# A change to a kernel

A Trainium2 kernel in Tile. Each change is traced through the code before it is run; then its result is given, and at the end why.

## The inputs

From the reference program:

~~~python
kernel_name = 'mk_hybrid_d1_jaxref_r4_fc7ed8'
~~~

The reference program's inputs, by name, type and shape:

~~~text
L0_attn_a_query: float32 [2, 1024, 512]
L0_attn_a_Wq: float32 [512, 512]
L0_attn_a_Wk: float32 [512, 512]
L0_attn_a_Wv: float32 [512, 512]
L0_attn_a_Wout: float32 [512, 512]
L0_attn_a_lambda_q1: float32 [16]
L0_attn_a_lambda_k1: float32 [16]
L0_attn_a_lambda_q2: float32 [16]
L0_attn_a_lambda_k2: float32 [16]
L0_attn_a_rms_weight: float32 [32]
L0_attn_b_ln_w: float32 [512]
L0_attn_b_ln_b: float32 [512]
L0_attn_b_W_in: float32 [512, 1536]
L0_attn_b_b_in: float32 [1536]
L0_attn_b_W_out: float32 [512, 512]
L0_attn_b_b_out: float32 [512]
L0_ffn_router_w: float32 [8, 512]
L0_ffn_down_w: float32 [8, 16, 512]
L0_ffn_up_w: float32 [8, 512, 16]
~~~

## The kernel

This version passes the check below.

~~~python
import math
from contextlib import ExitStack
import numpy as np
import concourse.bass as bass
import concourse.tile as tile
from concourse import mybir
from concourse.masks import make_identity
from concourse._compat import with_exitstack
F32 = mybir.dt.float32
AF = mybir.ActivationFunctionType
ALU = mybir.AluOpType
AX = mybir.AxisListType
PSUM = bass.MemoryType.PSUM
P = 128
NB, T, E = 2, 1024, 512
NT = NB * T
JT = T // P
NTILE = NT // P
EC = E // P
NH, HD = 16, 16
NQ = 4
NE, NI = 8, 16
LAMBDA_INIT = 0.8 - 0.6 * math.exp(-0.3 * 12)
EPS = 1e-5
NEG = -1e30
def constants():
    f = np.float32
    t = np.arange(T, dtype=f)
    def tiled(a):
        return np.ascontiguousarray(a.reshape(JT, P, -1).transpose(1, 0, 2).reshape(P, -1))
    inv = (f(1.0) / np.power(f(10000.0), np.arange(0, HD, 2, dtype=f) / f(HD))).astype(f)
    fr = np.outer(t, inv).astype(f)
    rope_a = np.concatenate([tiled(np.cos(fr)), tiled(np.sin(fr)), tiled(-np.sin(fr))], axis=1).astype(f)
    rot = E // 2
    inv = (f(1.0) / np.power(f(10000.0), np.arange(0, rot, 2, dtype=f) / f(rot))).astype(f)
    fr = (t[:, None] * inv[None, :]).astype(f)
    rope_b = np.concatenate([tiled(np.cos(fr)), tiled(np.sin(fr))], axis=1).astype(f)
    x = np.linspace(0.0, 1.0, T // 2 + 1)
    taps = np.fft.irfft(np.exp(-0.5 * (x / 0.15) ** 2), n=T)
    lag = (128 * np.arange(JT)[None, :, None] + np.arange(P)[None, None, :] - np.arange(P)[:, None, None]) % T
    filt_k = taps[lag].reshape(P, JT * P).astype(f)
    tri = np.tile(np.tril(np.ones((NE, NE), f), -1).reshape(1, -1), (P, 1))
    return {"c_rope_a": rope_a, "c_rope_b": rope_b, "c_filt": filt_k, "c_tri": tri}
@with_exitstack
def hybrid_layer_kernel(ctx: ExitStack, tc: tile.TileContext, i: dict, out: bass.AP):
    nc = tc.nc
    with tc.high_priority():
        nc.scalar.preload_act_table_set("natural_log_exp_and_others")
    const = ctx.enter_context(tc.tile_pool(name="const", bufs=1))
    stat = ctx.enter_context(tc.tile_pool(name="stat", bufs=4))
    x_dram = i["query"].rearrange("b (j p) e -> p (b j) e", p=P)
    out_v = out.rearrange("b (j p) e -> p (b j) e", p=P)
    ident = const.tile([P, P], F32, tag="ident", name="ident")
    make_identity(nc, ident)
    def rsqrt(v, n, key):
        r0 = stat.tile([P, n], F32, tag=f"r0_{n}", name=f"r0_{key}")
        nc.scalar.activation(r0, v, AF.Ln)
        nc.scalar.activation(r0, r0, AF.Exp, scale=-0.5)
        t = stat.tile([P, n], F32, tag=f"rt_{n}", name=f"rt_{key}")
        nc.vector.scalar_tensor_tensor(t, v, -0.5, r0, ALU.mult, ALU.mult)
        nc.vector.tensor_mul(t, t, r0)
        r = stat.tile([P, n], F32, tag=f"rr_{n}", name=f"rr_{key}")
        nc.vector.scalar_tensor_tensor(r, t, 1.5, r0, ALU.add, ALU.mult)
        return r
    def norm_stats(srcs, key):
        n = len(srcs)
        mv = stat.tile([P, n, 2], F32, tag=f"mv_{n}", name=f"mv_{key}")
        for k, s in enumerate(srcs):
            st = stat.tile([P, 6], F32, tag="bnst", name=f"bn_{key}_{k}")
            nc.vector.bn_stats(st, s)
            nc.vector.bn_aggr(mv[:, k, :], st)
        v = stat.tile([P, n], F32, tag=f"var_{n}", name=f"var_{key}")
        nc.vector.tensor_scalar_add(v, mv[:, :, 1], EPS)
        return mv, rsqrt(v, n, key)
    def normalize(dst, src, mv, rstd, k):
        nc.vector.tensor_scalar(
            dst, src, mv[:, k, 0:1], rstd[:, k : k + 1], ALU.subtract, ALU.mult
        )
    PLACE = [4, 5, 6, 7, 3, 2, 1, 0]
    late = ctx.enter_context(ExitStack())
    with ExitStack() as sa:
        keep = sa.enter_context(tc.tile_pool(name="keep", bufs=1))
        a_sb = [keep.tile([P, JT, E], F32, tag=f"a{b}", name=f"a_{b}") for b in range(NB)]
        wrms = keep.tile([P, 1], F32, tag="wrms", name="wrms")
        neg_lam = keep.tile([P, 1], F32, tag="neg_lam", name="neg_lam")
        with ExitStack() as sp:
            early = ExitStack()
            wa = early.enter_context(tc.tile_pool(name="wa", bufs=1, side="right"))
            proj = early.enter_context(tc.tile_pool(name="proj", bufs=2, side="right"))
            big = sp.enter_context(tc.tile_pool(name="big", bufs=1))
            tally = sp.enter_context(tc.tile_pool(name="tally", bufs=2))
            work = sp.enter_context(tc.tile_pool(name="work", bufs=2))
            ps_s = sp.enter_context(tc.tile_pool(name="ps_s", bufs=3, space=PSUM))
            ps_m = sp.enter_context(tc.tile_pool(name="ps_m", bufs=2, space=PSUM))
            def misc(name):
                return ps_m.tile([P, 512], F32, tag="misc", name=name)
            def spare(name):
                return ps_s.tile([P, 2, 512], F32, tag="s", name=name)[:, 0, :]
            xin = {}
            def load_x(n):
                xin[n] = proj.tile([P, E], F32, tag="xin", name=f"xin_{n}", bufs=4)
                nc.sync.dma_start(xin[n], x_dram[:, n, :])
            for n in range(4):
                load_x(n)
            rope_a = wa.tile([P, 3, JT, HD // 2], F32, tag="rope_a", name="rope_a_sb")
            nc.sync.dma_start(rope_a, i["c_rope_a"].rearrange("p (s j f) -> p s j f", s=3, j=JT))
            wqkv = wa.tile([P, EC, NQ, 384], F32, tag="wqkv", name="wqkv")
            for qt in range(NQ):
                for w, name in enumerate(("Wq", "Wk", "Wv")):
                    nc.sync.dma_start(
                        wqkv[:, :, qt, w * P : (w + 1) * P],
                        i[name][:, qt * P : (qt + 1) * P].rearrange("(c p) f -> p c f", p=P),
                    )
                if qt == 0:
                    for n in range(4, JT):
                        load_x(n)
            for k in range(4):
                nc.sync.dma_start(wrms[32 * k : 32 * k + 32, :], i["rms_weight"].rearrange("(p o) -> p o", o=1))
            lam_in = wa.tile([P, 4, HD], F32, tag="lam_in", name="lam_in")
            for k, name in enumerate(("lambda_q1", "lambda_q2", "lambda_k1", "lambda_k2")):
                nc.sync.dma_start(lam_in[:, k, :], i[name].partition_broadcast(P))
            wdr = const.tile([P, EC, P + NE], F32, tag="wdr", name="wdr_sb")
            nc.sync.dma_start(wdr, i["w_dr"].rearrange("(c p) f -> p c f", p=P))
            wup = const.tile([P, E], F32, tag="wup", name="wup_sb")
            nc.sync.dma_start(wup, i["w_up"])
            tri = const.tile([P, NE, NE], F32, tag="tri", name="tri_sb")
            nc.sync.dma_start(tri, i["c_tri"].rearrange("p (e f) -> p e f", e=NE))
            mask = big.tile([P, T], F32, tag="mask", name="mask")
            nc.gpsimd.memset(mask, 0.0)
            nc.gpsimd.affine_select(
                out=mask[:, T - P : T],
                in_=mask[:, T - P : T],
                compare_op=ALU.is_ge,
                fill=NEG,
                base=0,
                pattern=[[-1, P]],
                channel_multiplier=1,
            )
            qkpads = []
            for k in range(2):
                qp = wa.tile([P, 16, 32], F32, tag=f"qkpad{k}", name=f"qkpad{k}")
                nc.gpsimd.memset(qp, 0.0)
                qkpads.append(qp)
            vals = [big.tile([P, JT, P], F32, tag=f"v{k}", name=f"v{k}") for k in range(3)]
            lp = wa.tile([P, 2, HD], F32, tag="lp", name="lp")
            nc.vector.tensor_mul(lp, lam_in[:, 0:2, :], lam_in[:, 2:4, :])
            ls = wa.tile([P, 2], F32, tag="ls", name="ls")
            nc.vector.tensor_reduce(ls, lp, AX.X, ALU.add)
            nc.scalar.activation(ls, ls, AF.Exp)
            nc.vector.scalar_tensor_tensor(
                neg_lam, ls[:, 1:2], LAMBDA_INIT, ls[:, 0:1], ALU.subtract, ALU.subtract
            )
            nc.vector.tensor_scalar_mul(wrms, wrms, 1.0 - LAMBDA_INIT)
            xnT = {}
            def norm(b, g):
                xs = [xin[b * JT + 2 * g + k] for k in range(2)]
                mv, rstd = norm_stats(xs, f"a{b}_{g}")
                for k in range(2):
                    normalize(xs[k], xs[k], mv, rstd, k)
            def spread(b, j, bank):
                if j == 0:
                    xnT[b] = wa.tile([P, EC, T], F32, tag="xnT", name=f"xnT_{b}")
                xt = xin[b * JT + j]
                tp = bank(f"xnTp_{b}_{j}")
                for c in range(EC):
                    nc.tensor.transpose(tp[:, c * P : (c + 1) * P], xt[:, c * P : (c + 1) * P], ident)
                nc.scalar.copy(xnT[b][:, :, j * P : (j + 1) * P], tp.rearrange("p (c q) -> p c q", c=EC))
            qkT = {}
            COS, SIN, NSIN = range(3)
            def project(b, qt, j, bank, lo=0, hi=384):
                pp = bank(f"qkv_{b}_{qt}_{j}_{lo}")
                for c in range(EC):
                    nc.tensor.matmul(
                        pp[:, lo:hi],
                        xnT[b][:, c, j * P : (j + 1) * P],
                        wqkv[:, c, qt, lo:hi],
                        start=(c == 0),
                        stop=(c == EC - 1),
                    )
                if hi == 384:
                    nc.scalar.copy(vals[(b * NQ + qt) % 3][:, j, :], pp[:, 256:384])
                if lo == 256:
                    return
                key = f"{b}_{qt}_{j}"
                raw = proj.tile([P, 16, HD // 2, 2], F32, tag="raw", name=f"raw_{key}")
                nc.scalar.copy(raw, pp[:, 0:256].rearrange("p (g f s) -> p g f s", g=16, s=2))
                cos = rope_a[:, COS, j, None, :, None].to_broadcast([P, 16, HD // 2, 2])
                sin = rope_a[:, SIN, j, None, :].to_broadcast([P, 16, HD // 2])
                nsin = rope_a[:, NSIN, j, None, :].to_broadcast([P, 16, HD // 2])
                rb = proj.tile([P, 16, HD // 2, 2], F32, tag="rb", name=f"rb_{key}")
                nc.gpsimd.tensor_mul(rb[:, :, :, 0], raw[:, :, :, 1], nsin)
                nc.gpsimd.tensor_mul(rb[:, :, :, 1], raw[:, :, :, 0], sin)
                nc.gpsimd.tensor_mul(raw, raw, cos)
                nc.gpsimd.tensor_add(
                    qkpads[j % 2][:, :, 0:HD],
                    raw.rearrange("p g f s -> p g (f s)"),
                    rb.rearrange("p g f s -> p g (f s)"),
                )
            def turn(b, qt, j, bank):
                if j == 0:
                    qkT[b, qt] = big.tile([P, 2, 2, T], F32, tag="qkT", name=f"qkT_{b}_{qt}", bufs=2)
                tp = bank(f"qkTp_{b}_{qt}_{j}")
                qp = qkpads[j % 2]
                for c in range(4):
                    nc.tensor.transpose(
                        tp[:, c * P : (c + 1) * P],
                        qp[:, 4 * c : 4 * c + 4, :].rearrange("p g f -> p (g f)"),
                        ident,
                    )
                nc.scalar.copy(
                    qkT[b, qt][:, :, :, j * P : (j + 1) * P], tp.rearrange("p (s k q) -> p s k q", s=2, k=2)
                )
            PHASES = []
            for h in range(2):
                for e in range(4):
                    PHASES.append([(h, 7 - e, 5 * h + e, 0)] + ([(h, e - 1, 5 * h + e, 1)] if e else []))
            PHASES.insert(4, [(0, 3, 4, 1), (1, 3, 9, 1)])
            NP = len(PHASES)
            units = [(b, qt, blk) for b in range(NB) for qt in range(NQ) for blk in range(2)]
            NU = len(units)
            least, sums = {}, {}
            weights, turned = {}, {}
            held = {}
            def scores(n, ph):
                b, qt, blk = units[n]
                t = qkT[b, qt]
                rows = PHASES[ph]
                if ph == 0:
                    least[n] = tally.tile([P, 10, 2, 2], F32, tag="least", name=f"least_{n}")
                    sums[n] = [
                        tally.tile([P, 10, 2], F32, tag=f"sums{mm}", name=f"sums{mm}_{n}")
                        for mm in range(2)
                    ]
                    nc.gpsimd.memset(sums[n][0], 1.0)
                key = f"{n}_{ph}"
                s = [ps_s.tile([P, T], F32, tag="s", name=f"s{mm}_{key}") for mm in range(2)]
                ps = [
                    work.tile([P, T], F32, tag=f"p{mm}", name=f"p{mm}_{key}", bufs=(4, 2)[mm])
                    for mm in range(2)
                ]
                pieces, spans, at = [], [], 0
                for h, j, e, side in rows:
                    w = P * (j + 1)
                    spans.append((at, w, e, side))
                    for s0 in range(0, w, 512):
                        pieces.append((h, j, at + s0, s0, min(512, w - s0)))
                    at += w
                assert at == T
                for h, j, c0, s0, w in pieces:
                    for mm in range(2):
                        r0 = 64 * h + 32 * mm
                        nc.tensor.matmul(
                            s[mm][:, c0 : c0 + w],
                            t[r0 : r0 + HD, 0, blk, j * P : (j + 1) * P],
                            t[r0 : r0 + HD, 1, blk, s0 : s0 + w],
                            start=True,
                            stop=True,
                        )
                held[n, ph] = s, ps, spans
            def exponentials(n, ph):
                s, ps, spans = held[n, ph]
                for mm in range(2):
                    for c0, w, e, side in spans:
                        low = least[n][:, e, side, mm : mm + 1]
                        sv = s[mm][:, c0 : c0 + w]
                        nc.vector.tensor_tensor_reduce(
                            sv, sv, mask[:, T - w : T], -(HD**-0.5), 3.0e38, ALU.add, ALU.min, low
                        )
                    for c0, w, e, side in spans:
                        low = least[n][:, e, side, mm : mm + 1]
                        sv = s[mm][:, c0 : c0 + w]
                        nc.scalar.activation(
                            ps[mm][:, c0 : c0 + w],
                            sv,
                            AF.Exp,
                            bias=low,
                            scale=-1.0,
                            accum_out=sums[n][mm][:, e, side : side + 1],
                        )
            def join(n, ph):
                _, ps, spans = held.pop((n, ph))
                key = f"{n}_{ph}"
                (e0, i0), (e1, i1) = spans[0][2:], spans[-1][2:]
                if len(spans) == 1:
                    pick = (slice(None), slice(e0, e0 + 1), i0)
                elif e0 == e1:
                    pick = (slice(None), e0, slice(0, 2))
                else:
                    pick = (slice(None), slice(e0, e1 + 1, e1 - e0), 1)
                ratio = tally.tile([P, 2], F32, tag="ratio", name=f"ratio_{key}", bufs=4)
                rv = ratio[:, 0 : len(spans)]
                nc.vector.reciprocal(rv, sums[n][1][pick])
                nc.vector.scalar_tensor_tensor(rv, sums[n][0][pick], neg_lam, rv, ALU.mult, ALU.mult)
                for k, (c0, w, e, side) in enumerate(spans):
                    nc.vector.scalar_tensor_tensor(
                        ps[0][:, c0 : c0 + w],
                        ps[1][:, c0 : c0 + w],
                        ratio[:, k : k + 1],
                        ps[0][:, c0 : c0 + w],
                        ALU.mult,
                        ALU.add,
                    )
                weights[n, ph] = ps[0]
            def transpose(n, ph, half):
                if half == 0:
                    dt = work.tile([P, JT, P], F32, tag="dt", name=f"dt_{n}_{ph}", bufs=7)
                    k = 0
                    for h, j, _, _ in PHASES[ph]:
                        for kk in range(j + 1):
                            turned[n, h, j, kk] = (dt, k)
                            k += 1
                    weights[n, ph] = (weights[n, ph], dt)
                d, dt = weights[n, ph]
                tp = misc(f"dtp_{n}_{ph}_{half}")
                for k in range(4):
                    c0 = 512 * half + k * P
                    nc.tensor.transpose(tp[:, k * P : (k + 1) * P], d[:, c0 : c0 + P], ident)
                nc.scalar.copy(dt[:, 4 * half : 4 * half + 4, :], tp.rearrange("p (k q) -> p k q", k=4))
            def weigh(n, h):
                b, qt, blk = units[n]
                po = misc(f"po_{n}_{h}")
                col = 32 * (2 * blk + h)
                order = [[(7 - g, k) for k in range(8 - g)] + [(g, k) for k in range(g + 1)] for g in range(4)]
                for step in range(JT + 1):
                    for g in range(4):
                        j, k = order[g][step]
                        dt, at = turned[n, h, j, k]
                        c0 = 0 if j >= 4 else P
                        nc.tensor.matmul(
                            po[32 * g : 32 * g + 32, c0 : c0 + P],
                            vals[(b * NQ + qt) % 3][:, k, col : col + 32],
                            dt[:, at, :],
                            start=(k == 0),
                            stop=(k == j),
                            tile_position=(0, 32 * g),
                        )
                oT = work.tile([P, 2 * P], F32, tag="oT", name=f"oT_{n}_{h}")
                nc.scalar.copy(oT, po[:, 0 : 2 * P])
                turned[n, h] = oT
            def finish(n, h):
                key = f"{n}_{h}"
                oT = turned[n, h]
                tp = misc(f"oTp_{key}")
                for k in range(2):
                    nc.tensor.transpose(tp[:, k * P : (k + 1) * P], oT[:, k * P : (k + 1) * P], ident)
                turned[n, h] = tp
            def place(n, h):
                b, qt, blk = units[n]
                key = f"{n}_{h}"
                tp = turned[n, h]
                rec = tally.tile([P, 5, 2], F32, tag="rec", name=f"rec_{key}")
                nc.vector.reciprocal(rec, sums[n][0][:, 5 * h : 5 * h + 5, :])
                col = 32 * (4 * qt + 2 * blk + h)
                for side in range(2):
                    nc.vector.tensor_mul(
                        a_sb[b][:, 4 * side : 4 * side + 4, col : col + 32],
                        tp[:, side * P : (side + 1) * P].rearrange("p (g f) -> p g f", g=4),
                        rec[:, side : side + 4, side, None].to_broadcast([P, 4, 32]),
                    )
            small, large = {}, {}
            def at(which, t, what, *args):
                which.setdefault(t, []).append((what, args))
            def do(which, t):
                for what, args in which.pop(t, ()):
                    what(*args)
            for n in range(NU):
                t = n * NP
                nxt = n // 2 + 1
                if nxt < NB * NQ:
                    b, qt = divmod(nxt, NQ)
                    for k, (t_in, t_turn, t_v) in enumerate(((0, 3, 3), (1, 4, 4), (4, 6, 6), (5, 8, 8))):
                        j = 4 * (n % 2) + k
                        if qt == 0:
                            if j % 2 == 0:
                                for q in range(2):
                                    at(large, t + t_in - 12 + q, load_x, b * JT + j + q)
                                at(large, t + t_in - 4, norm, b, j // 2)
                            at(small, t + t_in - 1, spread, b, j, misc)
                        at(large, t + t_in, project, b, qt, j, misc, 0, 256)
                        at(large, t + t_v, project, b, qt, j, misc, 256, 384)
                        at(small, t + t_turn, turn, b, qt, j, misc)
                for h, (t_sum, t_end) in enumerate(((7, 8), (NP + 2, NP + 3))):
                    at(large, t + t_sum, weigh, n, h)
                    at(small, t + t_end, finish, n, h)
                    at(large, t + t_end, place, n, h)
            ordered = {mybir.EngineType.PE, mybir.EngineType.DVE, mybir.EngineType.Activation}
            with tc.manual_schedule(engines=ordered):
                for j in range(JT):
                    if j % 2 == 0:
                        norm(0, j // 2)
                    spread(0, j, spare)
                for j in range(JT + 1):
                    if j < JT:
                        project(0, 0, j, spare)
                    if j >= 1:
                        turn(0, 0, j - 1, spare)
                for t in range(NU * NP + 4):
                    now, last, old = (divmod(t - k, NP) if 0 <= t - k < NU * NP else None for k in range(3))
                    if now:
                        scores(*now)
                    if old:
                        transpose(*old, 0)
                        transpose(*old, 1)
                    do(small, t)
                    if now:
                        exponentials(*now)
                    if last:
                        join(*last)
                    do(large, t)
                    if t == (NU - 2) * NP:
                        early.close()
                        xpool = late.enter_context(
                            tc.tile_pool(name="xpool", bufs=1, side="right", reuse_waits="tile")
                        )
                        x_sb = xpool.tile([P, NTILE, E], F32, tag="x", name="x_sb")
                        for g in range(4):
                            nc.sync.dma_start(x_sb[:, 4 * g : 4 * g + 4, :], x_dram[:, 4 * g : 4 * g + 4, :])
                        mixw = sa.enter_context(
                            tc.tile_pool(name="mixw", bufs=1, side="right", reuse_waits="tile")
                        )
                        filt = mixw.tile([P, JT, P], F32, tag="filt", name="filt_sb")
                        nc.sync.dma_start(filt, i["c_filt"].rearrange("p (d q) -> p d q", d=JT))
                        wout = mixw.tile([P, EC, E], F32, tag="wout", name="wout_sb")
                        nc.sync.dma_start(wout, i["Wout"].rearrange("(c p) f -> p c f", p=P))
                        for c in range(EC):
                            nc.gpsimd.tensor_scalar_mul(wout[:, c, :], wout[:, c, :], wrms)
                assert not small and not large
        with ExitStack() as sb:
            wb = sb.enter_context(tc.tile_pool(name="wb", bufs=1, reuse_waits="tile"))
            work = sb.enter_context(tc.tile_pool(name="workb", bufs=2, reuse_waits="tile"))
            ps_w = sb.enter_context(tc.tile_pool(name="ps_w", bufs=6, space=PSUM))
            ps_t = sb.enter_context(tc.tile_pool(name="ps_t", bufs=2, space=PSUM))
            def load_b(name, src, shape):
                t = wb.tile(shape, F32, tag=name, name=f"{name}_sb")
                nc.sync.dma_start(t, src)
                return t
            win = wb.tile([P, EC, 3 * E], F32, tag="win", name="win_sb")
            for c in range(EC):
                nc.sync.dma_start(win[:, c, :], i["W_in"][c * P : (c + 1) * P, :])
            lnw = load_b("lnw", i["ln_w"].rearrange("(c p) -> p c", p=P), [P, EC])
            lnb = load_b("lnb", i["ln_b"].rearrange("(c p) -> p c", p=P), [P, EC])
            rope_b = load_b(
                "rope_b", i["c_rope_b"].rearrange("p (s j f) -> p s j f", s=2, j=JT), [P, 2, JT, E // 4]
            )
            wob = load_b("wob", i["W_out"].rearrange("(c p) f -> p c f", p=P), [P, EC, E])
            bias = wb.tile([P, 3 * E], F32, tag="bias", name="bias_sb")
            nc.sync.dma_start(bias, i["b_in"].partition_broadcast(P))
            bout = wb.tile([P, E], F32, tag="bout", name="bout_sb")
            nc.sync.dma_start(bout, i["b_out"].partition_broadcast(P))
            one = wb.tile([P, 1], F32, tag="one", name="one")
            nc.gpsimd.memset(one, 1.0)
            def wide(name):
                return ps_w.tile([P, 512], F32, tag="wide", name=name)
            def w2k(name, tag, bufs=2):
                return work.tile([P, E], F32, tag=tag, name=name, bufs=bufs)
            def transposed(dst, src, key):
                tp = ps_t.tile([P, 512], F32, tag="tp", name=f"tp_{key}")
                for c in range(EC):
                    nc.tensor.transpose(tp[:, c * P : (c + 1) * P], src[:, c * P : (c + 1) * P], ident)
                nc.scalar.copy(dst, tp.rearrange("p (c q) -> p c q", c=EC))
            def moments(n, key):
                st = stat.tile([P, 6], F32, tag="bnst", name=f"bn_{key}")
                nc.vector.bn_stats(st, x_sb[:, n, :])
                mv = stat.tile([P, 2], F32, tag="mv", name=f"mv_{key}")
                nc.vector.bn_aggr(mv, st)
                return mv
            ys, yns, yTs = {}, {}, {}
            def filtered(n):
                b, j = divmod(n, JT)
                y = wide(f"y_{n}")
                for k in range(JT):
                    nc.tensor.matmul(
                        y, filt[:, (j - k) % JT, :], a_sb[b][:, PLACE[k], :], start=(k == 0), stop=(k == JT - 1)
                    )
                sq = w2k(f"sq_{n}", "sq", bufs=1)
                nc.scalar.activation(sq, y, AF.Square)
                ms = stat.tile([P, NH], F32, tag="ms", name=f"ms_{n}")
                nc.vector.tensor_reduce(ms, sq.rearrange("p (h f) -> p h f", h=NH), AX.X, ALU.add)
                nc.vector.tensor_scalar(ms, ms, 1.0 / (2 * HD), EPS, ALU.mult, ALU.add)
                r = rsqrt(ms, NH, f"m{n}")
                yns[n] = w2k(f"yn_{n}", "yn", bufs=1)
                nc.vector.tensor_mul(
                    yns[n].rearrange("p (h f) -> p h f", h=NH),
                    y.rearrange("p (h f) -> p h f", h=NH),
                    r[:, :, None].to_broadcast([P, NH, 2 * HD]),
                )
            def mixed(n):
                yT = work.tile([P, EC, P], F32, tag="yT", name=f"yT_{n}", bufs=1)
                transposed(yT, yns[n], f"y{n}")
                yTs[n] = yT
            def projected(n):
                z = wide(f"z_{n}")
                for c in range(EC):
                    nc.tensor.matmul(z, yTs[n][:, c, :], wout[:, c, :], start=(c == 0), stop=(c == EC - 1))
                nc.vector.tensor_add(x_sb[:, n, :], x_sb[:, n, :], z)
            xTs, acts = {}, {}
            def expert_in(ns, which):
                key = f"f{which}_{ns[0]}"
                g = len(ns)
                mv = stat.tile([P, g, 2], F32, tag=f"mv_{g}", name=f"mv_{key}")
                for k, n in enumerate(ns):
                    st = stat.tile([P, 6], F32, tag="bnst", name=f"bn_{key}_{k}")
                    nc.vector.bn_stats(st, x_sb[:, n, :])
                    nc.vector.bn_aggr(mv[:, k, :], st)
                v = stat.tile([P, g], F32, tag=f"var_{g}", name=f"var_{key}")
                nc.vector.tensor_scalar_add(v, mv[:, :, 1], EPS)
                r = rsqrt(v, g, key)
                for k, n in enumerate(ns):
                    xn = w2k(f"xn_{key}_{k}", "xn")
                    engine = nc.gpsimd if g > 1 and k % 2 else nc.vector
                    engine.tensor_scalar(
                        xn, x_sb[:, n, :], mv[:, k, 0:1], r[:, k : k + 1], ALU.subtract, ALU.mult
                    )
                    xTs[n] = work.tile([P, EC, P], F32, tag="fxT", name=f"xT_{key}_{k}", bufs=4)
                    transposed(xTs[n], xn, f"{key}_{k}")
            def expert_mid(ns, which):
                key = f"f{which}_{ns[0]}"
                g = len(ns)
                sg = work.tile([P, 4, P], F32, tag="sg", name=f"sg_{key}")[:, 0:g, :]
                mx = stat.tile([P, g], F32, tag=f"mx_{g}", name=f"mx_{key}")
                w = stat.tile([P, g, NE], F32, tag=f"gw_{g}", name=f"gw_{key}")
                banks = []
                for k0 in range(0, g, 2):
                    part = ns[k0 : k0 + 2]
                    hr = wide(f"hr_{key}_{k0}")[:, 0 : len(part) * (P + NE)]
                    hr = hr.rearrange("p (k f) -> p k f", k=len(part))
                    for k, n in enumerate(part):
                        xT = xTs.pop(n)
                        for c in range(EC):
                            nc.tensor.matmul(
                                hr[:, k, :], xT[:, c, :], wdr[:, c, :], start=(c == 0), stop=(c == EC - 1)
                            )
                    banks.append((slice(k0, k0 + len(part)), hr[:, :, 0:P], hr[:, :, P : P + NE]))
                for ks, h, logits in banks:
                    nc.vector.tensor_scalar_max(sg[:, ks, :], h, -88.0)
                    nc.vector.tensor_reduce(mx[:, ks], logits, AX.X, ALU.max)
                    nc.vector.tensor_sub(
                        w[:, ks, :], logits, mx[:, ks, None].to_broadcast([P, ks.stop - ks.start, NE])
                    )
                nc.scalar.activation(w, w, AF.Exp)
                nc.scalar.activation(sg, sg, AF.Exp, scale=-1.0)
                nc.scalar.activation(sg, sg, AF.Ln, bias=one)
                nc.scalar.activation(sg, sg, AF.Exp, scale=-1.0)
                sm = stat.tile([P, g], F32, tag=f"sm_{g}", name=f"sm_{key}")
                nc.vector.tensor_reduce(sm, w, AX.X, ALU.add)
                nc.vector.reciprocal(sm, sm)
                nc.vector.tensor_mul(w, w, sm[:, :, None].to_broadcast([P, g, NE]))
                other = w[:, :, None, :].to_broadcast([P, g, NE, NE])
                own = w[:, :, :, None].to_broadcast([P, g, NE, NE])
                both = work.tile([P, 2, 4, NE, NE], F32, tag="xn", name=f"ranks_{key}")
                gt, eq = both[:, 0, 0:g], both[:, 1, 0:g]
                nc.vector.tensor_tensor(gt, other, own, ALU.is_gt)
                nc.vector.tensor_tensor(eq, other, own, ALU.is_equal)
                nc.vector.tensor_mul(eq, eq, tri[:, None, :, :].to_broadcast([P, g, NE, NE]))
                nc.vector.tensor_add(gt, gt, eq)
                rank = stat.tile([P, g, NE], F32, tag=f"rank_{g}", name=f"rank_{key}")
                nc.vector.tensor_reduce(rank, gt, AX.X, ALU.add)
                gate = stat.tile([P, g, NE], F32, tag=f"gate_{g}", name=f"gate_{key}")
                nc.vector.scalar_tensor_tensor(gate, rank, 1.5, w, ALU.is_lt, ALU.mult)
                for ks, h, _ in banks:
                    nc.vector.tensor_mul(sg[:, ks, :], sg[:, ks, :], h)
                sgv = sg.rearrange("p k (e f) -> p k e f", e=NE)
                nc.vector.tensor_mul(sgv, sgv, gate[:, :, :, None].to_broadcast([P, g, NE, NI]))
                acts[key] = sg
            def expert_out(ns, which):
                key = f"f{which}_{ns[0]}"
                g = len(ns)
                sg = acts.pop(key)
                tp = ps_t.tile([P, 4, P], F32, tag="tp", name=f"atp_{key}")[:, 0:g, :]
                for k in range(g):
                    nc.tensor.transpose(tp[:, k, :], sg[:, k, :], ident)
                aT = work.tile([P, 4, P], F32, tag="aT", name=f"aT_{key}", bufs=1)[:, 0:g, :]
                nc.scalar.copy(aT, tp)
                for k, n in enumerate(ns):
                    po = wide(f"po_{key}_{k}")
                    nc.tensor.matmul(po, aT[:, k, :], wup, start=True, stop=True)
                    nc.vector.tensor_add(x_sb[:, n, :], x_sb[:, n, :], po)
                    if which == 1:
                        nc.sync.dma_start(out_v[:, n, :], x_sb[:, n, :])
            def prepare():
                lnb_w = work.tile([P, EC, P], F32, tag="hT", name="lnb_w", bufs=1)
                nc.vector.tensor_copy(lnb_w, lnb[:, :, None].to_broadcast([P, EC, P]))
                for s in range(3):
                    pb = wide(f"pbias_{s}")
                    for c in range(EC):
                        nc.tensor.matmul(
                            pb, lnb_w[:, c, :], win[:, c, s * E : (s + 1) * E], start=(c == 0), stop=(c == EC - 1)
                        )
                    nc.vector.tensor_add(bias[:, s * E : (s + 1) * E], bias[:, s * E : (s + 1) * E], pb)
                for c in range(EC):
                    nc.gpsimd.tensor_scalar_mul(win[:, c, :], win[:, c, :], lnw[:, c : c + 1])
            hTs, qkvs, QTs, acc, wss = {}, {}, {}, {}, {}
            def attn_in(n):
                key = f"b{n}"
                mv = moments(n, key)
                v = stat.tile([P, 2], F32, tag="var_b", name=f"var_{key}")
                nc.vector.tensor_scalar_add(v[:, 0:1], mv[:, 1:2], EPS)
                nc.vector.tensor_scalar(v[:, 1:2], mv[:, 1:2], 1.0 + EPS, EPS * EPS, ALU.mult, ALU.add)
                r = rsqrt(v, 2, key)
                hn = w2k(f"hn_{key}", "hn", bufs=1)
                nc.vector.tensor_scalar(hn, x_sb[:, n, :], mv[:, 0:1], r[:, 1:2], ALU.subtract, ALU.mult)
                hTs[n] = work.tile([P, EC, P], F32, tag="hT", name=f"hT_{key}", bufs=1)
                transposed(hTs[n], hn, key)
                xb = w2k(f"xb_{key}", "xn")
                nc.gpsimd.tensor_scalar(xb, x_sb[:, n, :], mv[:, 0:1], r[:, 0:1], ALU.subtract, ALU.mult)
                nc.gpsimd.tensor_add(xb, xb, bout)
                nc.gpsimd.tensor_add(x_sb[:, n, :], x_sb[:, n, :], xb)
            def rope(t, j, key):
                left = t[:, 0 : E // 2].rearrange("p (f s) -> p f s", s=2)
                cos = rope_b[:, 0, j, :, None].to_broadcast([P, E // 4, 2])
                sin = rope_b[:, 1, j, :]
                ra = work.tile([P, E // 4, 2], F32, tag="ra", name=f"ra_{key}")
                rb = work.tile([P, E // 4, 2], F32, tag="rb", name=f"rb_{key}")
                nc.vector.tensor_mul(ra, left, cos)
                nc.vector.scalar_tensor_tensor(rb[:, :, 0], left[:, :, 1], -1.0, sin, ALU.mult, ALU.mult)
                nc.gpsimd.tensor_mul(rb[:, :, 1], left[:, :, 0], sin)
                nc.gpsimd.tensor_add(left, ra, rb)
            def attn_qkv(n, s):
                b, j = divmod(n, JT)
                key = f"{'qkv'[s]}{n}"
                pq = wide(f"pq_{key}")
                for c in range(EC):
                    nc.tensor.matmul(
                        pq, hTs[n][:, c, :], win[:, c, s * E : (s + 1) * E], start=(c == 0), stop=(c == EC - 1)
                    )
                t = qkvs[n, s] = w2k(f"qkv_{key}", f"qkv{s}", bufs=1 + (s < 2))
                nc.vector.tensor_add(t, pq, bias[:, s * E : (s + 1) * E])
                if s < 2:
                    rope(t, j, key)
                if s == 1:
                    n2 = stat.tile([P, 1], F32, tag="n2", name=f"n2_{n}")
                    sq = w2k(f"ksq_{n}", "sq", bufs=1)
                    nc.scalar.activation(sq, t, AF.Square, accum_out=n2)
                    qkvs[n, "rn"] = rsqrt(n2, 1, f"n{n}")
                if s == 2:
                    nc.gpsimd.tensor_mul(t, t, qkvs[n, 1])
                    rn = qkvs[n, "rn"]
                    if j == 0:
                        acc[b] = work.tile([P, E], F32, tag="acc", name=f"acc_{b}", bufs=1)
                        nc.vector.tensor_scalar_mul(acc[b], t, rn)
                    else:
                        nc.vector.scalar_tensor_tensor(acc[b], t, rn, acc[b], ALU.mult, ALU.add)
            def attn_q(n):
                QTs[n] = work.tile([P, EC, P], F32, tag="QT", name=f"QT_{n}", bufs=10)
                transposed(QTs[n], qkvs[n, 0], f"q{n}")
            def attn_sum(b):
                pc = wide(f"pc_{b}")
                for c in range(EC):
                    nc.tensor.matmul(pc[:, c : c + 1], acc[b][:, c * P : (c + 1) * P], one, start=True, stop=True)
                col = stat.tile([P, EC], F32, tag="acol", name=f"acol_{b}")
                nc.vector.tensor_copy(col, pc[:, 0:EC])
                wss[b] = work.tile([P, EC, E], F32, tag="ws", name=f"ws_{b}", bufs=1)
                for c in range(EC):
                    nc.vector.tensor_scalar_mul(wss[b][:, c, :], wob[:, c, :], col[:, c : c + 1])
            def attn_out(n):
                py = wide(f"py_{n}")
                for c in range(EC):
                    nc.tensor.matmul(py, QTs[n][:, c, :], wss[n // JT][:, c, :], start=(c == 0), stop=(c == EC - 1))
                nc.vector.tensor_add(x_sb[:, n, :], x_sb[:, n, :], py)
            with tc.manual_schedule(engines={mybir.EngineType.PE}):
                group = [[4 * g + k for k in range(4)] for g in range(4)]
                for t in range(NTILE + 4):
                    def due(what, lag, *args, listed=False):
                        n = t - lag
                        if 0 <= n < NTILE:
                            what([n] if listed else n, *args)
                    due(mixed, 1)
                    due(filtered, 0)
                    due(expert_out, 3, 0, listed=True)
                    if t == 17:
                        expert_out(group[0], 1)
                    due(attn_qkv, 4, 1)
                    due(expert_in, 2, 0, listed=True)
                    if t == 2:
                        prepare()
                    if t == 16:
                        expert_in(group[0], 1)
                    due(attn_qkv, 4, 0)
                    due(expert_mid, 2, 0, listed=True)
                    if t == 12:
                        attn_sum(0)
                        attn_out(0)
                    if 12 <= t < 19:
                        attn_out(t - 11)
                    if t == 16:
                        expert_mid(group[0], 1)
                    if t == 19:
                        expert_in(group[1], 1)
                    due(attn_qkv, 4, 2)
                    due(projected, 1)
                    due(attn_in, 3)
                    due(attn_q, 4)
                expert_mid(group[1], 1)
                attn_sum(1)
                expert_out(group[1], 1)
                for n in range(8, 14):
                    attn_out(n)
                expert_in(group[2], 1)
                for n in range(14, 16):
                    attn_out(n)
                expert_mid(group[2], 1)
                expert_in(group[3], 1)
                expert_out(group[2], 1)
                expert_mid(group[3], 1)
                expert_out(group[3], 1)
def kernel(**inputs):
    import concourse.bacc as bacc
    from concourse.bass_utils import run_bass_kernel_spmd
    src = {k: np.asarray(v) for k, v in inputs.items()}
    arrays = {}
    for name in ("query", "Wq", "Wk", "Wv", "Wout", "lambda_q1", "lambda_k1", "lambda_q2", "lambda_k2", "rms_weight"):
        arrays[name] = src["L0_attn_a_" + name]
    for name in ("ln_w", "ln_b", "W_in", "b_in", "W_out", "b_out"):
        arrays[name] = src["L0_attn_b_" + name]
    arrays["w_dr"] = np.concatenate(
        [src["L0_ffn_down_w"].reshape(NE * NI, E).T, src["L0_ffn_router_w"].T], axis=1
    )
    arrays["w_up"] = src["L0_ffn_up_w"].transpose(0, 2, 1).reshape(NE * NI, E)
    arrays.update(constants())
    arrays = {"in_" + k: np.ascontiguousarray(v) for k, v in arrays.items()}
    nc = bacc.Bacc("TRN2", target_bir_lowering=False, num_devices=1)
    args = {
        k[3:]: nc.dram_tensor(k, a.shape, mybir.dt.from_np(a.dtype), kind="ExternalInput").ap()
        for k, a in arrays.items()
    }
    out = nc.dram_tensor("out_dram", (NB, T, E), F32, kind="ExternalOutput").ap()
    with tile.TileContext(nc) as tc:
        hybrid_layer_kernel(tc, args, out)
    r = run_bass_kernel_spmd(nc, [arrays], core_ids=[0])
    return r.results[0]["out_dram"]
~~~

## The check

Each version is built for the chip and then run in the instruction-level simulator with its race detector on. The run must end, and the outputs must be finite and agree with the reference within bounds. A version can fail by a data race, a semaphore race, a deadlock, NaN or inf, wrong values, a read of memory that it has not written, or a refusal by the build. The simulator fills memory that was never written with NaN and refuses most reads of bytes that still belong to an earlier tile. Tile gives a tile its slot at its first write; tiles of one tag take their slots in the order in which the code first writes them, while other ready work may be reordered; a deadlock over slots is found when the kernel is built.

## Change 1, to the kernel above

~~~diff
--- before.py
+++ after.py
@@ -493,8 +493,8 @@
                 for c in range(EC):
                     nc.tensor.matmul(z, yTs[n][:, c, :], wout[:, c, :], start=(c == 0), stop=(c == EC - 1))
                 nc.vector.tensor_add(x_sb[:, n, :], x_sb[:, n, :], z)
-            xTs, acts = {}, {}
-            def expert_in(ns, which):
+            scales, xns, xTs, hidden, acts = {}, {}, {}, {}, {}
+            def expert_norm(ns, which):
                 key = f"f{which}_{ns[0]}"
                 g = len(ns)
                 mv = stat.tile([P, g, 2], F32, tag=f"mv_{g}", name=f"mv_{key}")
@@ -506,21 +506,24 @@
                 nc.vector.tensor_scalar_add(v, mv[:, :, 1], EPS)
                 r = rsqrt(v, g, key)
                 for k, n in enumerate(ns):
-                    xn = w2k(f"xn_{key}_{k}", "xn")
-                    engine = nc.gpsimd if g > 1 and k % 2 else nc.vector
-                    engine.tensor_scalar(
-                        xn, x_sb[:, n, :], mv[:, k, 0:1], r[:, k : k + 1], ALU.subtract, ALU.mult
-                    )
-                    xTs[n] = work.tile([P, EC, P], F32, tag="fxT", name=f"xT_{key}_{k}", bufs=4)
-                    transposed(xTs[n], xn, f"{key}_{k}")
-            def expert_mid(ns, which):
+                    scales[n] = (nc.gpsimd if k % 2 else nc.vector), mv[:, k, 0:1], r[:, k : k + 1]
+                if g == 1:
+                    expert_scale(n)
+            def expert_scale(n):
+                engine, mean, r = scales.pop(n)
+                xns[n] = w2k(f"xn_{n}", "xn")
+                engine.tensor_scalar(xns[n], x_sb[:, n, :], mean, r, ALU.subtract, ALU.mult)
+            def expert_turn(ns, which):
+                for n in ns:
+                    if n in scales:
+                        expert_scale(n)
+                    key = f"f{which}_{n}"
+                    xTs[n] = work.tile([P, EC, P], F32, tag="fxT", name=f"xT_{key}", bufs=4)
+                    transposed(xTs[n], xns.pop(n), key)
+            def expert_hidden(ns, which):
                 key = f"f{which}_{ns[0]}"
-                g = len(ns)
-                sg = work.tile([P, 4, P], F32, tag="sg", name=f"sg_{key}")[:, 0:g, :]
-                mx = stat.tile([P, g], F32, tag=f"mx_{g}", name=f"mx_{key}")
-                w = stat.tile([P, g, NE], F32, tag=f"gw_{g}", name=f"gw_{key}")
-                banks = []
-                for k0 in range(0, g, 2):
+                hidden[key] = banks = []
+                for k0 in range(0, len(ns), 2):
                     part = ns[k0 : k0 + 2]
                     hr = wide(f"hr_{key}_{k0}")[:, 0 : len(part) * (P + NE)]
                     hr = hr.rearrange("p (k f) -> p k f", k=len(part))
@@ -531,6 +534,13 @@
                                 hr[:, k, :], xT[:, c, :], wdr[:, c, :], start=(c == 0), stop=(c == EC - 1)
                             )
                     banks.append((slice(k0, k0 + len(part)), hr[:, :, 0:P], hr[:, :, P : P + NE]))
+            def expert_gate(ns, which):
+                key = f"f{which}_{ns[0]}"
+                g = len(ns)
+                banks = hidden.pop(key)
+                sg = work.tile([P, 4, P], F32, tag="sg", name=f"sg_{key}")[:, 0:g, :]
+                mx = stat.tile([P, g], F32, tag=f"mx_{g}", name=f"mx_{key}")
+                w = stat.tile([P, g, NE], F32, tag=f"gw_{g}", name=f"gw_{key}")
                 for ks, h, logits in banks:
                     nc.vector.tensor_scalar_max(sg[:, ks, :], h, -88.0)
                     nc.vector.tensor_reduce(mx[:, ks], logits, AX.X, ALU.max)
@@ -589,8 +599,8 @@
                     nc.vector.tensor_add(bias[:, s * E : (s + 1) * E], bias[:, s * E : (s + 1) * E], pb)
                 for c in range(EC):
                     nc.gpsimd.tensor_scalar_mul(win[:, c, :], win[:, c, :], lnw[:, c : c + 1])
-            hTs, qkvs, QTs, acc, wss = {}, {}, {}, {}, {}
-            def attn_in(n):
+            hns, hTs, qkvs, QTs, acc, wss = {}, {}, {}, {}, {}, {}
+            def attn_norm(n):
                 key = f"b{n}"
                 mv = moments(n, key)
                 v = stat.tile([P, 2], F32, tag="var_b", name=f"var_{key}")
@@ -599,12 +609,14 @@
                 r = rsqrt(v, 2, key)
                 hn = w2k(f"hn_{key}", "hn", bufs=1)
                 nc.vector.tensor_scalar(hn, x_sb[:, n, :], mv[:, 0:1], r[:, 1:2], ALU.subtract, ALU.mult)
-                hTs[n] = work.tile([P, EC, P], F32, tag="hT", name=f"hT_{key}", bufs=1)
-                transposed(hTs[n], hn, key)
+                hns[n] = hn
                 xb = w2k(f"xb_{key}", "xn")
                 nc.gpsimd.tensor_scalar(xb, x_sb[:, n, :], mv[:, 0:1], r[:, 0:1], ALU.subtract, ALU.mult)
                 nc.gpsimd.tensor_add(xb, xb, bout)
                 nc.gpsimd.tensor_add(x_sb[:, n, :], x_sb[:, n, :], xb)
+            def attn_turn(n):
+                hTs[n] = work.tile([P, EC, P], F32, tag="hT", name=f"hT_b{n}", bufs=1)
+                transposed(hTs[n], hns.pop(n), f"b{n}")
             def rope(t, j, key):
                 left = t[:, 0 : E // 2].rearrange("p (f s) -> p f s", s=2)
                 cos = rope_b[:, 0, j, :, None].to_broadcast([P, E // 4, 2])
@@ -618,6 +630,11 @@
             def attn_qkv(n, s):
                 b, j = divmod(n, JT)
                 key = f"{'qkv'[s]}{n}"
+                if s == 2:
+                    n2 = stat.tile([P, 1], F32, tag="n2", name=f"n2_{n}")
+                    sq = w2k(f"ksq_{n}", "sq", bufs=1)
+                    nc.scalar.activation(sq, qkvs[n, 1], AF.Square, accum_out=n2)
+                    rn = rsqrt(n2, 1, f"n{n}")
                 pq = wide(f"pq_{key}")
                 for c in range(EC):
                     nc.tensor.matmul(
@@ -627,14 +644,8 @@
                 nc.vector.tensor_add(t, pq, bias[:, s * E : (s + 1) * E])
                 if s < 2:
                     rope(t, j, key)
-                if s == 1:
-                    n2 = stat.tile([P, 1], F32, tag="n2", name=f"n2_{n}")
-                    sq = w2k(f"ksq_{n}", "sq", bufs=1)
-                    nc.scalar.activation(sq, t, AF.Square, accum_out=n2)
-                    qkvs[n, "rn"] = rsqrt(n2, 1, f"n{n}")
                 if s == 2:
                     nc.gpsimd.tensor_mul(t, t, qkvs[n, 1])
-                    rn = qkvs[n, "rn"]
                     if j == 0:
                         acc[b] = work.tile([P, E], F32, tag="acc", name=f"acc_{b}", bufs=1)
                         nc.vector.tensor_scalar_mul(acc[b], t, rn)
@@ -657,51 +668,66 @@
                 for c in range(EC):
                     nc.tensor.matmul(py, QTs[n][:, c, :], wss[n // JT][:, c, :], start=(c == 0), stop=(c == EC - 1))
                 nc.vector.tensor_add(x_sb[:, n, :], x_sb[:, n, :], py)
-            with tc.manual_schedule(engines={mybir.EngineType.PE}):
+            with tc.manual_schedule(engines=ordered):
                 group = [[4 * g + k for k in range(4)] for g in range(4)]
                 for t in range(NTILE + 4):
                     def due(what, lag, *args, listed=False):
                         n = t - lag
                         if 0 <= n < NTILE:
                             what([n] if listed else n, *args)
+                    due(expert_norm, 2, 0, listed=True)
+                    due(filtered, 0)
                     due(mixed, 1)
-                    due(filtered, 0)
                     due(expert_out, 3, 0, listed=True)
                     if t == 17:
                         expert_out(group[0], 1)
+                    due(attn_norm, 3)
                     due(attn_qkv, 4, 1)
-                    due(expert_in, 2, 0, listed=True)
+                    due(expert_turn, 2, 0, listed=True)
                     if t == 2:
                         prepare()
+                    due(attn_qkv, 4, 0)
+                    due(expert_hidden, 2, 0, listed=True)
                     if t == 16:
-                        expert_in(group[0], 1)
-                    due(attn_qkv, 4, 0)
-                    due(expert_mid, 2, 0, listed=True)
+                        expert_norm(group[0], 1)
+                        expert_turn(group[0], 1)
                     if t == 12:
                         attn_sum(0)
                         attn_out(0)
                     if 12 <= t < 19:
                         attn_out(t - 11)
+                    due(expert_gate, 2, 0, listed=True)
                     if t == 16:
-                        expert_mid(group[0], 1)
+                        expert_hidden(group[0], 1)
+                    due(attn_qkv, 4, 2)
+                    if t == 16:
+                        expert_gate(group[0], 1)
+                    due(projected, 1)
+                    due(attn_turn, 3)
+                    due(attn_q, 4)
+                    if t == 18:
+                        expert_norm(group[1], 1)
                     if t == 19:
-                        expert_in(group[1], 1)
-                    due(attn_qkv, 4, 2)
-                    due(projected, 1)
-                    due(attn_in, 3)
-                    due(attn_q, 4)
-                expert_mid(group[1], 1)
+                        expert_turn(group[1], 1)
+                expert_hidden(group[1], 1)
                 attn_sum(1)
+                expert_gate(group[1], 1)
+                for n in range(8, 12):
+                    attn_out(n)
                 expert_out(group[1], 1)
-                for n in range(8, 14):
-                    attn_out(n)
-                expert_in(group[2], 1)
-                for n in range(14, 16):
-                    attn_out(n)
-                expert_mid(group[2], 1)
-                expert_in(group[3], 1)
+                expert_norm(group[2], 1)
+                attn_out(12)
+                attn_out(13)
+                expert_turn(group[2], 1)
+                expert_hidden(group[2], 1)
+                attn_out(14)
+                attn_out(15)
+                expert_gate(group[2], 1)
+                expert_norm(group[3], 1)
                 expert_out(group[2], 1)
-                expert_mid(group[3], 1)
+                expert_turn(group[3], 1)
+                expert_hidden(group[3], 1)
+                expert_gate(group[3], 1)
                 expert_out(group[3], 1)
 def kernel(**inputs):
     import concourse.bacc as bacc
~~~

### Trace

1. Hunks in order.
- `expert_in` splits into `expert_norm` (stats), `expert_scale` (tag `xn`, bufs 2) and `expert_turn` (tag `fxT`, bufs 4; PSUM tag `tp`, bufs 2). New dicts are `scales, xns, hidden` and, further down, `hns`.
- `expert_mid` splits into `expert_hidden` (PSUM tag `wide`, bufs 6) and `expert_gate` (tag `sg`, bufs 2; ranks in `xn`).
- `attn_in` splits into `attn_norm` (`hn` bufs 1, `xb` in `xn`) and `attn_turn` (`hT` bufs 1).
- In `attn_qkv` the Square, `n2` and `rsqrt` move from s==1 to s==2; `sq` has bufs 1.
- The second `manual_schedule` takes `ordered` (PE, DVE, Activation) instead of PE alone, and the calls are reordered. `filtered` now precedes `mixed`.

2. Names. `ordered` is assigned earlier in the same function, so it is bound. In `expert_norm`, `expert_scale(n)` under `if g == 1` uses the loop's last `n`, the only one. `expert_turn` calls `expert_scale` only `if n in scales`, so a g==1 tile is not scaled twice. At t=16, tile 14 has left `xns` and `xTs` (by `expert_hidden([14])`) before group 0 inserts keys 0 to 3. `hidden` keys carry `which` and `ns[0]`, so `f0_14` and `f1_0` differ. The tile name `xn_0` occurs in both passes; the slots go by tag, and default tile names repeat in loops anyway. Nothing printed makes that an error.

3. Does `filtered(t)` before `mixed(t-1)` deadlock on `yn` (bufs 1)? At t=1, DVE's `tensor_mul` into `yn_1` needs the slot of `yn_0`, which is freed by the four transposes in `mixed(0)`, later in code but on PE.
- PE at t=1 runs the `y_1` matmuls (a free `wide` bank), then the transposes of `yn_0`, which was written at t=0. They need a `tp` bank.
- `tp` banks are freed by ACT copies. At a middle step t=8 the earlier ones are the copies of `attn_turn(4)` and `attn_q(3)` at the end of t=7. ACT reaches them before Square of `y_8`.
- Nothing PE does up to `mixed(7)` needs `yn_8`. ACT's Square, Ln and Exp of `filtered(8)` need only `y_8` and DVE operations ahead of the multiply.
- The copy into `yT_7` needs `yT_6` free, which `projected(6)` does on PE at t=7.
So DVE pauses until PE passes `mixed(t-1)`, and there is no cycle. The dependence points across engines to work that never waits on that multiply. The last case, t=16, has only `mixed(15)`.
The passing kernel already calls `load_x(4..7)` with `bufs=4` before anything has read tiles 0 to 3, so a write ahead in code of the reader that frees its slot is an accepted form, there on an unordered queue.

4. `xn` (bufs 2) at t=8: `xn_6` (DVE), `xb_b5` (GpSimd), then `ranks` in `expert_gate([6])`. `xn_6` is freed by PE in `expert_turn([6])`, ahead of the gate. `xb_b5` is freed by GpSimd after `x_sb` is updated, which waits on DVE's earlier `hn`. The third tile therefore finds a slot.
At t=16 group 0 takes four `xn` in turn: `xn_2` waits for the transposes of `xn_0`, next on PE after `expert_hidden([14])` and not dependent on `xn_2`. At t=18 `expert_norm(group[1])` has g=4, so it takes no `xn` slot; it keeps `mv_4` and `rr_4` until t=19, with 4 buffers each.

5. `hn` and `hT`, bufs 1. `attn_norm(t-3)` writes `hn`; the preceding one was read by `attn_turn(t-4)` at step t-1. `attn_turn(t-3)` comes after `attn_qkv(t-4)` with s = 1, 0 and 2, the last readers of the old `hT`. `lnb_w`, same tag, is read out at t=2, and the first `hT` comes at t=3. These close.

6. Values in `x_sb`. At step t, `expert_norm(t-2)` needs `projected(t-2)`, done at the end of t-1. `attn_norm(t-3)` follows `expert_out(t-3)` in the same step.
Second pass: group 0 at t=16 needs `attn_out(0..3)`, done by t=14. Group 1 is normalised at t=18, after `attn_out(7)` of that step, which is `attn_out(t - 11)`. In the tail, `attn_out(8..11)` precedes `expert_norm(group[2], 1)`, and 12 to 15 precede `expert_norm(group[3], 1)`. No stale statistics are found.

7. `attn_qkv` with s==2: does the Square read the right k? `qkvs[n, 1]` is written and roped at s==1 of the same step; RoPE's last write is GpSimd's `tensor_add(left, ra, rb)`, ordered by Tile. The later `tensor_mul(t, t, qkvs[n, 1])` writes v, not k, so `n2` is unchanged in value. `rn` is now local and used in that call. `sq` was freed by `filtered`'s reduce earlier on DVE. ACT and DVE alternate in code order here without a backward need.

8. `attn_sum(0)` at t=12 needs `acc_0` through n=7, finished at t=11; `acc_1` first appears in `attn_qkv(8, 2)` later in t=12. `ws_1` is written after `attn_out(7)`. `QT` peaks at 8 live of 10.

9. `wide`, 6 banks. At t=16 `hr` of 14 is gated before `hidden(group0)` takes two banks, then `pq` of v takes one. In the tail, group 2 holds two `hr` while `py_14` and `py_15` come and are added by DVE before the gate: four at most. No bank waits on a DVE operation behind its own consumer.
PSUM is used a whole bank per tile, and `start` groups sharing a bank (`hr` k=0, 1) run one after the other. The Trainium skill (PSUM page) says `first_mm` clears bits, not data, so the finished first half survives.

10. `sg` (bufs 2): at t=16 `sg` of 14 and of group 0 are live, since 13's was freed by `expert_out([13])` in that step. At t=17 both are read out before `expert_gate([15])`. In the tail `expert_out(group[2])` precedes `expert_gate(group[3])`. `fxT` never exceeds four.

11. Operand legality: `expert_scale` puts odd k on GpSimd with SBUF operands only, as the skill's PSUM page requires of that engine. No buffer grows.

12. Weighing: every moved read has its writer earlier, and each tag's wait resolves. The riskiest access is the `yn_t` write ahead of `mixed(t-1)` with one slot, now with DVE in fixed order; it closes because `transposed(yT, yns[n], f"y{n}")` sits on PE and depends only on earlier work. The remaining doubt is how the builder orders that slot. The forecast is a pass.

Verdict before the run: it passes the check (chance of passing: 83 in 100).

### Result

The version passed the check. It also gave the right result on a Trainium2 chip.

## Why change 1 passed

A near version deadlocked:

~~~text
DeadlockException: Deadlock detected!
Tile xn_f1_4_2_11493 (needed by I-11494, InstTensorScalarPtr from kernel.py::511) is waiting for a slot of tag 'xn' of pool 'workb' (bufs=2); all of that tag's slots are held by xn_f1_4_0_11489, xn_f1_4_1_11491.
If the tiles on a line above must be live at the same time, raise bufs= for their tag or give some of them another tag.
  line 750, in kernel: with tile.TileContext(nc) as tc:
~~~

From that version to this one:

~~~diff
--- before.py
+++ after.py
@@ -494,5 +494,5 @@
                     nc.tensor.matmul(z, yTs[n][:, c, :], wout[:, c, :], start=(c == 0), stop=(c == EC - 1))
                 nc.vector.tensor_add(x_sb[:, n, :], x_sb[:, n, :], z)
-            xns, xTs, hidden, acts = {}, {}, {}, {}
+            scales, xns, xTs, hidden, acts = {}, {}, {}, {}, {}
             def expert_norm(ns, which):
                 key = f"f{which}_{ns[0]}"
@@ -507,12 +507,15 @@
                 r = rsqrt(v, g, key)
                 for k, n in enumerate(ns):
-                    xn = w2k(f"xn_{key}_{k}", "xn")
-                    engine = nc.gpsimd if g > 1 and k % 2 else nc.vector
-                    engine.tensor_scalar(
-                        xn, x_sb[:, n, :], mv[:, k, 0:1], r[:, k : k + 1], ALU.subtract, ALU.mult
-                    )
-                    xns[n] = xn
+                    scales[n] = (nc.gpsimd if k % 2 else nc.vector), mv[:, k, 0:1], r[:, k : k + 1]
+                if g == 1:
+                    expert_scale(n)
+            def expert_scale(n):
+                engine, mean, r = scales.pop(n)
+                xns[n] = w2k(f"xn_{n}", "xn")
+                engine.tensor_scalar(xns[n], x_sb[:, n, :], mean, r, ALU.subtract, ALU.mult)
             def expert_turn(ns, which):
                 for n in ns:
+                    if n in scales:
+                        expert_scale(n)
                     key = f"f{which}_{n}"
                     xTs[n] = work.tile([P, EC, P], F32, tag="fxT", name=f"xT_{key}", bufs=4)
~~~

The easiest place to break is tag `xn` of `workb` (`bufs=2`) once `ordered` fixes DVE order as well as PE order.

The near version's `expert_norm(group[1], 1)` at t=18 wrote four `xn` tiles, while their transposes come only at t=19 in `expert_turn(group[1], 1)`. The message names exactly this: `xn_f1_4_2` waits, with `xn_f1_4_0` and `xn_f1_4_1` holding both slots.

The code gives the likely rest of the cycle. At t=19 PE reaches `due(attn_q, 4)` for n=15 before `expert_turn`. That transposes `qkvs[15, 0]`, whose DVE add stands behind `xn_f1_4_2` on DVE. PE therefore waits on DVE, and DVE waits on PE's transposes of the first tile.

Here `expert_norm` only stores `scales[n]` when g is 4. `expert_turn` runs `if n in scales: expert_scale(n)` directly before each tile's own transposes, after `attn_q(15)`. The third tile then waits only for transposes that PE reaches without it.

The rule comes from the message and code: on ordered engines, when all of the tag's slots are held, a tile's first write must not stand ahead of work that PE needs before it can free the slot.

In the original kernel, `engines={mybir.EngineType.PE}` left DVE unordered, and the scaling and transposes stood together in `expert_in`.

The trace in hindsight. The forecast was right. Step 4 decided it: it saw that `expert_norm(group[1])` "takes no `xn` slot" at t=18, and that group 0's third tile waits only on transposes next on PE. It did not follow group 1 at t=19 past `attn_q(15)`, which is where early scaling closes the cycle, and step 12 ranked the one-slot `yn` write above it. The recounts hold: 8 live `QT` tiles of 10, two `hr` banks plus two `py` in the tail, `attn_out(3)` at t=14. Step 12's remaining doubt, how the builder orders the `yn` slot, is settled by the pass: the program was built and ran.

To carry over. When a change puts DVE under a manual order and separates the writes of a group from the PE work that frees their slots, compare the group's size with the tag's `bufs` and check whether PE, before reaching the freeing work, needs anything that stands behind those writes on DVE.
